# A change to a kernel

A Trainium2 kernel in Tile. Each change is traced through the code before it is run; then its result is given, and at the end why.

## The inputs

From the reference program:

~~~python
kernel_name = 'mk_macaron_d2_jaxref_r4_c1d1af'
~~~

The reference program's inputs, by name, type and shape:

~~~text
L0_attn_x: float32 [8, 1024, 256]
L0_attn_Wqkv_w: float32 [768, 256]
L0_attn_Wqkv_b: float32 [768]
L0_attn_out_w: float32 [256, 256]
L0_attn_out_b: float32 [256]
L0_attn_gamma_raw: float32 [16]
L0_ffn_w_gate: float32 [704, 256]
L0_ffn_w_up: float32 [704, 256]
L0_ffn_w_down: float32 [256, 704]
L1_attn_w_q: float32 [256, 256]
L1_attn_w_k: float32 [256, 256]
L1_attn_w_v: float32 [256, 256]
L1_attn_w_o: float32 [256, 256]
L1_attn_gate: float32 [16]
L1_attn_memories: float32 [4, 16, 16, 16]
L1_attn_memory_norms: float32 [4, 16, 16]
L1_ffn_W1: float32 [1024, 256]
L1_ffn_b1: float32 [1024]
L1_ffn_W2: float32 [256, 1024]
L1_ffn_b2: float32 [256]
~~~

## The kernel

This version passes the check below. Parts that the changes do not touch are left out, as marked.

~~~python
from contextlib import ExitStack
from types import SimpleNamespace
import concourse.bass as bass
import concourse.tile as tile
from concourse import mybir
from concourse.masks import make_identity
from concourse._compat import with_exitstack
F32 = mybir.dt.float32
F32R = mybir.dt.float32r
I32 = mybir.dt.int32
AF = mybir.ActivationFunctionType
ALU = mybir.AluOpType
AX = mybir.AxisListType
PSUM = bass.MemoryType.PSUM
P = 128
D = 256
H = 16
HD = 16
HT = 8
G = 4
TG = G * P
# ... lines 22 to 25 left out
FP4_LEAST = 1.25 * FP4_MAGIC
FP4_TIE = 1.0 + 2.0**-22
# ... lines 28 to 54 left out
):
    nc = tc.nc
    NB, S, _ = x.shape
    NG = NB * S // TG
    GB = S // TG
    CB = S // P
    NI = w_gate.shape[0]
    NM = memories.shape[0]
# ... lines 63 to 67 left out
    WP = 88
# ... lines 69 to 72 left out
    xn_pool = ctx.enter_context(tc.tile_pool(name="xn_pool", bufs=1))
    ln_pool = ctx.enter_context(tc.tile_pool(name="ln_pool", bufs=2))
# ... lines 75 to 78 left out
    raw = raw_stack.enter_context(tc.tile_pool(name="raw", bufs=1, side="right"))
# ... lines 80 to 87 left out
    X = []
# ... lines 89 to 111 left out
    mem_d = w_l1.tile([P, 2, NM, HD], F32, name="mem_d")
# ... lines 113 to 134 left out
    nc.gpsimd.affine_select(
        out=blk8, in_=ones[:, 0:HT], pattern=[[-HD, HT]], compare_op=ALU.is_ge, fill=0.0, base=0,
        channel_multiplier=1,
    )
    nc.gpsimd.affine_select(
        out=blk8, in_=blk8, pattern=[[HD, HT]], compare_op=ALU.is_ge, fill=0.0, base=HD - 1,
# ... lines 141 to 143 left out
    nc.vector.tensor_reduce(
        pm, blk8.rearrange("p (h e) -> p e h", e=2), AX.X, ALU.add
    )
    def order_keeper():
        last = {}
        def pin(ins):
            e = ins.ins.engine
            if e in last:
                tc.add_manual_dep(
                    ins.ins, last[e].name,
                    mybir.DependencyInfo(
                        mybir.DependencyClass.NoSync, mybir.DependencyReason.DATA
                    ),
                    reason="order",
                )
# ... lines 159 to 172 stand in the diff
                    r.bitcast(I32), va.bitcast(I32), -0.5, float(RSQRT_SEED), ALU.mult, ALU.add
# ... lines 174 to 180 stand in the diff
            pin(nc.vector.scalar_tensor_tensor(r, h, 1.5, r, ALU.add, ALU.mult))
        return seed, newton, newton, newton, newton
    def statistics(sizes, dues):
        mv = ln_pool.tile([P, NG * G, 2], F32, tag="ln_mv", name="ln_mv")
        lr = ln_pool.tile([P, NG * G], F32, tag="ln_r", name="ln_r")
        lb = ln_pool.tile([P, NG * G], F32, tag="ln_b", name="ln_b")
# ... lines 187 to 203 stand in the diff
            n, span = len(shares), due - begun
# ... lines 205 to 216 stand in the diff
                nc.scalar.activation(
                    dst[:, j, :], X[g][:, j, :], AF.Identity, bias=lb[:, n : n + 1]
# ... lines 219 to 241 stand in the diff
        lo = pool.tile([P, D], F32, tag="b_lo", name="b_lo")
        nc.vector.tensor_tensor(lo, b, hi.bitcast(F32), ALU.subtract)
        top = pool.tile([P, D], F32, tag="b_top", name="b_top")
        nc.vector.tensor_scalar(top, hi.bitcast(F32), ident[:, 0:1], None, ALU.mult)
        nc.vector.scalar_tensor_tensor(rows, lo, ident[:, 1:2], top, ALU.mult, ALU.add)
    def fp4_scale(v, pool, mul):
        vb = v.rearrange("p (b k) -> p b k", k=16)
        np_, nb, _ = vb.shape
        am = pool.tile([P, nb], F32, tag="q_am", name="q_am")[:np_]
        nc.vector.tensor_reduce(am, vb, AX.X, ALU.max, apply_absolute_value=True)
        sc = pool.tile([P, nb], F32, tag="q_sc", name="q_sc")[:np_]
        nc.vector.tensor_scalar(sc, am, -1.0 / 6.0, -1e-12, ALU.mult, ALU.min)
        rs = pool.tile([P, nb], F32, tag="q_rs", name="q_rs")[:np_]
        nc.vector.tensor_scalar(rs, sc, -FP4_TIE, None, ALU.mult)
        nc.vector.reciprocal(rs, rs)
        mul.tensor_tensor(vb, vb, rs[:, :, None].to_broadcast([np_, nb, 16]), ALU.mult)
        return sc
    def fp4_round(v, sc, pool, mul):
        vb = v.rearrange("p (b k) -> p b k", k=16)
        np_, nb, _ = vb.shape
        mg = pool.tile([P, nb * 16], F32, tag="q_mg", name="q_mg")[:np_]
        nc.scalar.activation(mg, v, AF.Abs, scale=FP4_MAGIC)
        nc.vector.scalar_tensor_tensor(v, mg, FP4_LEAST, v, ALU.max, ALU.add)
        nc.vector.scalar_tensor_tensor(v, mg, FP4_LEAST, v, ALU.max, ALU.subtract)
        mul.tensor_tensor(vb, vb, sc[:, :, None].to_broadcast([np_, nb, 16]), ALU.mult)
    def transpose_group(src, dst, psum, tag, both_act=False, pin=lambda ins: ins):
        for k in range(2):
            pt = psum.tile([P, TG], F32, tag=tag, name="pt")
            for j in range(G):
                pin(
                    nc.tensor.transpose(
                        pt[:, j * P : (j + 1) * P], src[:, j, k * P : (k + 1) * P], ident
                    )
                )
            if k == 0 or both_act:
                nc.scalar.copy(dst[:, k, :], pt)
            else:
                pin(nc.vector.tensor_copy(dst[:, k, :], pt))
    def fp4_first(xn, mg, pool):
        v = xn.rearrange("p t d -> p (t d)")
        vb = v.rearrange("p (b k) -> p b k", k=16)
# ... lines 283 to 299 stand in the diff
    with (
        tc.tile_pool(name="prep_ps", bufs=2, space=PSUM, side="right") as prep_ps,
        tc.tile_pool(name="prep_q", bufs=2, side="right") as prep_q,
    ):
        for q in range(2):
            parts = []
            for src, dst in ((wg_n, wg), (wu_n, wu)):
                half = src[:, 4 * q : 4 * q + 4, :].rearrange("p c k -> p (c k)")
                parts.append((src, dst, half, fp4_scale(half, prep_q, nc.gpsimd)))
            for src, dst, half, sc in parts:
                fp4_round(half, sc, prep_q, nc.gpsimd)
                for k in range(2):
                    pt = prep_ps.tile([P, 4, WP], F32, tag="pt", name="pt")
                    for c in range(4):
                        nc.tensor.transpose(
                            pt[:, c, :], src[:, 4 * q + c, k * P : (k + 1) * P], ident[:WP, :WP]
                        )
# ... lines 317 to 326 stand in the diff
        for i, (k0, kn) in enumerate(DCH):
            pt = ps.tile([P, D], F32, tag=tag, name="ptd")
            for c in range(2):
                nc.tensor.transpose(
                    pt[:kn, c * P : (c + 1) * P], wd_n[:, c, k0 : k0 + kn], ident
                )
            nc.scalar.copy(wd[:kn, i, :], pt[:kn, :])
# ... lines 334 to 355 left out
    def prep_decay(prep):
# ... lines 357 to 364 left out
        nc.vector.scalar_tensor_tensor(A0.lng, A0.lng, 0.0, ea, ALU.min, ALU.subtract)
# ... lines 366 to 389 left out
    def prep_ternary(w, raw_w, prep, ps, tag):
# ... lines 391 to 393 left out
        nc.vector.tensor_reduce(
            ab, raw_w.rearrange("p k n -> p (k n)"), AX.X, ALU.add, apply_absolute_value=True
# ... lines 396 to 400 left out
        nc.vector.reciprocal(rc, rc)
        for q in range(2):
# ... lines 403 to 407 left out
            nc.vector.scalar_tensor_tensor(
                w[:, part, :].rearrange("p k n -> p (k n)"), wf, 0.5, lo,
                ALU.is_gt, ALU.subtract,
            )
    memb = w_l1.tile([P, 2, NM, 2, HD], F32, name="memb")
# ... lines 413 to 416 left out
    def prep_memory(prep):
# ... lines 418 to 432 left out
                    nrm_d[:, c, m : m + 1], 1.0, ALU.mult, ALU.mult,
                )
        nc.scalar.activation(gsig, gsig, AF.Sigmoid)
        nc.vector.tensor_scalar(gneg, gsig, -1.0, 1.0, ALU.mult, ALU.add)
        nc.vector.tensor_copy(
# ... lines 438 to 444 stand in the diff
            ps_t = st.enter_context(tc.tile_pool(name="f0_pt", bufs=2, space=PSUM))
            ps_h = st.enter_context(tc.tile_pool(name="f0_ph", bufs=2, space=PSUM))
            ps_o = st.enter_context(tc.tile_pool(name="f0_po", bufs=1, space=PSUM))
# ... lines 448 to 456 stand in the diff
                xts[g] = xn
            def norm_scale(g):
                xn = xts[g]
                xts[g] = (xn, scale(xn.rearrange("p t d -> p (t d)"), lnp, NI + 88))
            def norm_turn(g):
                xn = xts[g][0] if g else xts[g]
                xt = lnp.tile([P, 2, TG], F32, tag="xt", name="xt")
                transpose_group(xn, xt, ps_t, "pt", both_act=True)
                xts[g] = xt
            def scale(v, pool, at):
                vb = v.rearrange("p (b k) -> p b k", k=16)
                _, nb, _ = vb.shape
                am, sp = qp[:, at : at + nb], qp[:, at + nb : at + 2 * nb]
                pin(nc.vector.tensor_reduce(am, vb, AX.X, ALU.max, apply_absolute_value=True))
                pin(nc.vector.tensor_scalar(sp, am, -1.0 / 6.0, -1e-12, ALU.mult, ALU.min))
                rs = pool.tile([P, nb], F32, tag="q_rs", name="q_rs")
                pin(nc.vector.tensor_scalar(rs, sp, -FP4_TIE, None, ALU.mult))
                pin(nc.vector.reciprocal(rs, rs))
                sc = pool.tile([P, nb], F32, tag="q_sc", name="q_sc")
                nc.scalar.copy(sc, sp)
                pin(
                    nc.gpsimd.tensor_tensor(
                        vb, vb, rs[:, :, None].to_broadcast([P, nb, 16]), ALU.mult
                    )
                )
                return sc
            def round_(parts):
                for v, sc, mg in parts:
                    nc.scalar.activation(mg, v, AF.Abs, scale=FP4_MAGIC)
                    for op in (ALU.add, ALU.subtract):
                        pin(
                            nc.vector.scalar_tensor_tensor(v, mg, FP4_LEAST, v, ALU.max, op)
                        )
                    vb = v.rearrange("p (b k) -> p b k", k=16)
                    pin(
                        nc.gpsimd.tensor_tensor(
                            vb, vb, sc[:, :, None].to_broadcast(list(vb.shape)), ALU.mult
                        )
                    )
            def x_part(g):
                xn, sc = xts[g]
                mg = lnp.tile([P, G * D], F32, tag="q_mg", name="q_mg", bufs=1)
                return xn.rearrange("p t d -> p (t d)"), sc, mg
            def hidden(i):
                g, j = divmod(i, G)
                xt = xts[g]
                h = hp.tile([P, NI], F32, tag="h", name="h")
                for q in range(2):
                    cols = slice(q * NHALF, (q + 1) * NHALF)
                    pg = ps_h.tile([P, NHALF], F32, tag="pg", name="pg", bufs=1)
                    pu = ps_h.tile([P, NHALF], F32, tag="pu", name="pu")
                    for w, ps in ((wg, pg), (wu, pu)):
                        for k in range(2):
                            nc.tensor.matmul(
                                ps,
                                lhsT=xt[:, k, j * P : (j + 1) * P],
                                rhs=w[:, k, cols],
                                start=(k == 0),
                                stop=(k == 1),
                            )
                    sg = hp.tile([P, NHALF], F32, tag="sg", name="sg")
                    nc.scalar.activation(sg, pg, AF.Silu)
                    pin(nc.vector.tensor_tensor(h[:, cols], sg, pu, ALU.mult))
                hs[i] = h
            def rounding(i):
                parts = []
                if i % G == 2 and i // G + 1 < NG:
                    parts.append(x_part(i // G + 1))
                if i:
                    parts.append((*hs[i - 1], qp[:, 0:NI]))
                round_(parts)
            def turn(i):
                h, _ = hs.pop(i)
                ht = hp.tile([P, len(DCH), P], F32, tag="ht", name="ht")
                pa = ps_t.tile([P, 4, P], F32, tag="pt", name="pt")
# ... lines 532 to 534 left out
                pb = ps_t.tile([P, 2, P], F32, tag="pt", name="pt")
# ... lines 536 to 540 left out
            def down(i):
                g, j = divmod(i, G)
                ht = hts.pop(i)
                po = ps_o.tile([P, D], F32, tag="po", name="po")
                for c, (_, kn) in enumerate(DCH):
                    nc.tensor.matmul(
                        po,
# ... lines 548 to 552 left out
                pin(
                    nc.vector.scalar_tensor_tensor(
                        X[g][:, j, :], po, 0.5, X[g][:, j, :], ALU.mult, ALU.add
                    )
                )
            def first(i):
# ... lines 559 to 561 left out
                if i < NG * G:
                    hidden(i)
                rounding(i)
                if i < NG * G:
                    hs[i] = (hs[i], scale(hs[i], hp, NI))
                if g + 1 < NG:
                    if j == 0:
                        norm(g + 1)
                    elif j == 1:
                        norm_scale(g + 1)
# ... lines 572 to 579 stand in the diff
                        raw_stack.close()
                        load_a0()
                    elif i == 5:
                        with tc.tile_pool(name="prep_a0", bufs=1) as prep:
                            prep_decay(prep)
                    elif i in (6, 9):
                        w_t, rows = ((w1, w1_t), (w2, w2_t))[i // 9]
                        pool = raw_w_stack.enter_context(tc.tile_pool(name="raw_w", bufs=1))
                        raw_w[0] = pool.tile(list(w_t.shape), F32, name="raw_w")
# ... lines 589 to 591 left out
                    elif i in (8, 11):
                        with tc.tile_pool(name="prep_f1", bufs=1) as prep:
                            prep_ternary((w1, w2)[i // 11], raw_w[0], prep, ps_o, "po")
                        raw_w_stack.close()
                    elif i == 12:
                        with tc.tile_pool(name="prep_m", bufs=1) as prep:
                            prep_memory(prep)
            n = NG * G
            for i in range(n + 3):
                if i <= n:
                    first(i)
                if 0 <= i - 2 < n:
# ... lines 604 to 610 stand in the diff
            tp = st.enter_context(tc.tile_pool(name="f1_t", bufs=4))
            ps_t = st.enter_context(tc.tile_pool(name="f1_pt", bufs=2, space=PSUM))
# ... lines 613 to 626 stand in the diff
                xn = xns.pop(g)
                xh = lnp.tile([P, 2, TG], F32R, tag="xh", name="xh")
                xl = lnp.tile([P, 2, TG], F32R, tag="xl", name="xl")
                for k in range(2):
                    pt = ps_t.tile([P, TG], F32, tag="pt", name="pt")
                    for j in range(G):
                        nc.tensor.transpose(
# ... lines 634 to 644 stand in the diff
                for f in range(NF):
                    ph = ps_h.tile([P, TG], F32, tag="ph", name="ph")
                    for k in range(2):
                        for xt in (xh, xl):
                            nc.tensor.matmul(
                                ph,
                                lhsT=w1[:, k, f * P : (f + 1) * P],
                                rhs=xt[:, k, :],
                                start=(k == 0 and xt is xh),
                                stop=(k == 1 and xt is xl),
                            )
# ... lines 656 to 664 stand in the diff
                for j in range(G):
                    po = ps_o.tile([P, D], F32, tag="po", name="po")
                    nc.tensor.matmul(po, lhsT=ones_r, rhs=b2_r, start=True, stop=False)
                    for f in range(NF):
                        for ht in (hh, hl):
                            nc.tensor.matmul(
                                po,
                                lhsT=ht[:, f, j * P : (j + 1) * P],
                                rhs=w2[:, f, :],
# ... lines 674 to 696 stand in the diff
        rows = slice(32 * r, 32 * r + 32)
        for m in range(2):
            pin(
                nc.tensor.matmul(
                    sc[:, m, :], lhsT=kt[rows, m, :], rhs=qz[rows, m], start=True, stop=True
                )
            )
    def weigh_score(pin, sc, weight, ap):
        at = ap.tile([P, 4, P], F32, tag="at", name="at")
        pin(
            nc.vector.tensor_tensor(
                at, sc.rearrange("p m (e t) -> p (m e) t", e=2), weight, ALU.mult
# ... lines 709 to 711 left out
    def spaced_values(pool):
        out = []
        for n in range(4):
            vz = pool.tile([P, HT, 3, HD], F32, name=f"vz_{n}")
            nc.gpsimd.memset(vz[:, :, 1, :], 0.0)
            out.append(vz)
        return out
    def state_products(pin, kd, vz, pst):
        for m in range(2):
            for r in range(4):
                pin(
                    nc.tensor.matmul(
                        pst[32 * r : 32 * r + 32, m],
# ... lines 725 to 730 left out
    def state_update(pin, pst, before, sp):
        after = sp.tile([P, 2, 2, HD], F32, tag="state", name="state")
        if before is None:
            pin(
                nc.vector.tensor_tensor(
                    after, pst, pm[:, None, :, None].to_broadcast([P, 2, 2, HD]), ALU.mult
                )
            )
        else:
            for e in range(2):
                pin(
                    nc.vector.scalar_tensor_tensor(
                        after[:, :, e, :], pst[:, :, e, :], pm[:, e : e + 1],
                        before[:, :, e, :], ALU.mult, ALU.add,
                    )
                )
        return after
    def recalled(pin, qs, before, py):
        for m in range(2):
            for r in range(4):
                rows = slice(32 * r, 32 * r + 32)
                pin(
                    nc.tensor.matmul(
                        py[rows, m, :],
                        lhsT=before[rows, m].rearrange("p e i -> p (e i)"),
# ... lines 756 to 761 left out
    def weighed(pin, vz, ats, py, begin):
        for m in range(2):
            for e in range(2):
                for r in range(4):
                    pair = vz[:, 4 * m + r].rearrange("p a i -> p (a i)")
                    pin(
                        nc.tensor.matmul(
                            py[32 * r : 32 * r + 32, m, :],
                            lhsT=pair[:, HD * e : HD * e + 2 * HD],
                            rhs=ats[r][:, 2 * m + e, :],
                            start=begin and m == 0 and e == 0,
# ... lines 773 to 775 left out
                    )
    def whole(pin, dst, parts):
        for n, (lhsT, rhs) in enumerate(parts):
            pin(
                nc.tensor.matmul(
# ... lines 781 to 787 stand in the diff
            ap = st.enter_context(tc.tile_pool(name="a0_at", bufs=8))
            sp = st.enter_context(tc.tile_pool(name="a0_s", bufs=3))
            vp = st.enter_context(tc.tile_pool(name="a0_v", bufs=1))
            ps_b = st.enter_context(tc.tile_pool(name="a0_pb", bufs=2, space=PSUM))
# ... lines 792 to 800 stand in the diff
                ln.normalize(xn, g)
                xns[g] = xn
            def norm_turn(g):
                xt = lnp.tile([P, 2, TG], F32, tag="xt", name="xt")
                transpose_group(xns.pop(g), xt, ps_b, "pb", both_act=True, pin=pin)
# ... lines 806 to 808 left out
                proj[g] = (xt, qz, qg, kt)
            def project(g, m, of_q, ps=ps_b, tag="pb"):
                xt, qz, qg, kt = proj[g]
                pp = ps.tile([P, TG], F32, tag=tag, name="pq" if of_q else "pk")
                lo = m * P if of_q else D + m * P
                whole(pin, pp, [(A0.wqkv[:, k, lo : lo + P], xt[:, k, :]) for k in range(2)])
# ... lines 815 to 824 left out
                def decayed():
                    pin(
                        nc.vector.scalar_tensor_tensor(
# ... lines 828 to 830 left out
                            A0.gq[:, m, None, :].to_broadcast([P, G, P]),
                            ALU.add,
# ... lines 833 to 835 left out
                later.append(decayed)
            def settle():
                for do in later:
                    do()
                later.clear()
            def keys(i):
                g, j = divmod(i, G)
                xt, _, _, kt = proj[g]
# ... lines 844 to 876 left out
            for i in range(n + 3):
# ... lines 878 to 886 left out
                if 0 <= a < n:
                    vz, kd = chunk[a]
                    _, qz, qg, kt = proj[a // G]
                    cols = slice(a % G * P, (a % G + 1) * P)
                    scs = []
                    for r in range(4):
                        sc = ps_s.tile([P, 2, 2 * P], F32, tag="sc", name="sc")
                        score_products(pin, kt[:, :, cols], qz[:, :, :, cols], sc, r)
                        scs.append(sc)
                if 0 <= b < n:
                    vz_b, ats, before, qg_b = chunk.pop(b)
                    py = ps_m.tile([P, 2, P], F32, tag="pm", name="py")
                    if before is not None:
                        cols = slice(b % G * P, (b % G + 1) * P)
                        recalled(pin, lambda m: qg_b[:, m, cols], before, py)
                    weighed(pin, vz_b, ats, py, before is None)
                    yt = cp.tile([P, 2, P], F32, tag="yt", name="yt")
                    nc.scalar.copy(yt, py)
                    ys[b] = yt
                if 0 <= a < n:
                    ats = [weigh_score(pin, scs[r], A0.dec[:, r], ap) for r in range(4)]
                    before = state.pop(a, None)
                    if kd is not None:
                        pst = ps_m.tile([P, 2, 2, HD], F32, tag="pm", name="pst")
                        state_products(pin, kd, vz, pst)
                        kept = None
                        if before is not None:
                            kept = sp.tile([P, 2, 2, HD], F32, tag="kept", name="kept")
                            pin(
                                nc.vector.tensor_tensor(
                                    kept, before,
                                    A0.gs[:, :, None, None].to_broadcast([P, 2, 2, HD]),
# ... lines 919 to 921 left out
                        state[i] = state_update(pin, pst, kept, sp)
                    chunk[a] = (vz, ats, before, qg)
                ahead = i < n and g + 1 < NG
                if ahead and j == 0:
                    norm_turn(g + 1)
                if i < n:
                    keys(i)
                    if ahead:
                        project(g + 1, j // 2, j % 2 == 0)
# ... lines 931 to 943 stand in the diff
                    whole(
                        pin, po,
                        [(ones_r, A0.ob2)] + [(yt[:, m, :], A0.ow[:, m, :]) for m in range(2)],
                    )
                    def added(po=po, xc=X[c // G][:, c % G, :]):
# ... lines 949 to 955 stand in the diff
            cp = st.enter_context(tc.tile_pool(name="a1_c", bufs=2))
            ap = st.enter_context(tc.tile_pool(name="a1_at", bufs=5))
            sp = st.enter_context(tc.tile_pool(name="a1_s", bufs=3))
            vp = st.enter_context(tc.tile_pool(name="a1_v", bufs=1))
            ps_s = st.enter_context(tc.tile_pool(name="a1_ps", bufs=4, space=PSUM))
            ps_n = st.enter_context(tc.tile_pool(name="a1_pn", bufs=1, space=PSUM))
# ... lines 962 to 971 stand in the diff
                xn = xn_pool.tile([P, G, D], F32, tag="xn", name="xn")
                ln.normalize(xn, g)
                xns[g] = xn
            def norm_turn(g, banks, both_act=True):
                xt = bp.tile([P, 2, TG], F32, tag="xt", name="xt")
                xn = xns.pop(g)
                for k in range(2):
                    pt = bank(banks[k], [P, TG], "pt")
                    for j in range(G):
                        pin(
                            nc.tensor.transpose(
                                pt[:, j * P : (j + 1) * P], xn[:, j, k * P : (k + 1) * P], ident
                            )
                        )
                    if k == 0 or both_act:
                        nc.scalar.copy(xt[:, k, :], pt)
                    else:
                        pin(nc.vector.tensor_copy(xt[:, k, :], pt))
                sq = bp.tile([P, 2, TG], F32, tag="sq", name="sq")
                sk = bp.tile([P, 2, TG], F32, tag="sk", name="sk")
                proj[g] = (xt, sq, sk)
            def project(g, m, of_q, pp):
                xt, sq, sk = proj[g]
                w, dst = (wq, sq) if of_q else (wkv, sk)
                whole(
                    pin, pp, [(w[:, k, m * P : (m + 1) * P], xt[:, k, :]) for k in range(2)]
# ... lines 998 to 1001 left out
                def elu():
                    pin(
                        nc.vector.scalar_tensor_tensor(
                            dst[:, m, :], pp, 0.0, ee, ALU.max, ALU.add
# ... lines 1006 to 1011 left out
            def running_sum(g, m):
                sk = proj[g][2]
                kc = lnp.tile([P, TG], F32, tag=f"kc_{m}", name="kc", bufs=1)
                pin(
                    nc.vector.tensor_tensor_scan(
                        kc, ones[:, 0:1].to_broadcast([P, TG]), sk[:, m, :],
                        0.0 if g % GB == 0 else carry[m], ALU.mult, ALU.add,
# ... lines 1019 to 1024 left out
            def divisors(g, pr):
                xt, sq, sk = proj[g]
# ... lines 1027 to 1044 left out
            def weigh(b):
# ... lines 1046 to 1049 left out
                wide = [P, 8, NM, 2]
# ... lines 1051 to 1074 left out
                def shares():
# ... lines 1076 to 1097 left out
            def keys(i):
                g, j = divmod(i, G)
                xt, sq, sk = proj[g][:3]
# ... lines 1101 to 1155 left out
            for i in range(n + 5):
# ... lines 1157 to 1159 left out
                if i == 0:
                    waiting = []
                    for u in range(min(GB + 1, NG)):
                        norm_turn(u, (2, 3), False)
                        if u < GB and u + 1 < NG:
                            xns[u + 1] = xn_pool.tile([P, G, D], F32, tag="xn", name="xn")
                        for v in range(G if u < GB else 1):
                            pp = ps_s.tile([P, TG], F32, tag="sc", name="pq" if v % 2 else "pk")
                            waiting.append((project(u, v // 2, v % 2 == 1, pp), u, v))
                            if u < GB and u + 1 < NG:
                                ln.normalize(xns[u + 1], u + 1, v)
                            if len(waiting) > 1 or u == GB:
                                elu, *at_ = waiting.pop(0)
# ... lines 1173 to 1175 left out
                        if u:
                            if waiting and waiting[0][1] == u - 1:
                                waiting.pop(0)[0]()
# ... lines 1179 to 1197 left out
                        scs[r] = ps_s.tile([P, 2, 2 * P], F32, tag="sc", name="sc")
                        score_products(pin, sk[:, :, cols], qz, scs[r], r)
                def remembered(r):
                    if 0 <= b < n:
                        pmos[r] = bank(r, [P, 2, NM * 2 * HD], "pmo")
                        memory_products(b, r, pmos[r])
                def weigh_one(r):
                    if 0 <= a < n:
                        ats[r] = weigh_score(
                            pin, scs[r], tri[:, None, :].to_broadcast([P, 4, P]), ap
# ... lines 1208 to 1221 left out
                if 0 <= b < n:
# ... lines 1223 to 1228 left out
                    nt = cp.tile([P, 2, P], F32, tag="nt", name="nt")
                    nc.scalar.copy(nt, py)
                    chunk[b] = (nt, mo, rw_b)
                if 0 <= a < n:
                    psd = bank(1, [P, 64 + NR + 32], "psd")
                    pst = psd[:, 0:64].rearrange("p (m e i) -> p m e i", m=2, e=2)
                    if kd is not None:
                        state_products(pin, kd, vz, pst)
                divide = j == 3 and t < NG
                if divide:
                    divisors(t, bank(3, [P, TG], "pr"))
                if 0 <= a < n:
                    rt = proj[a // G][3]
                    pin(
                        nc.tensor.transpose(
                            psd[:, 64 : 64 + NR + 32], rt[:, a % G * P : (a % G + 1) * P],
                            ident[: NR + 32, : NR + 32],
                        )
# ... lines 1247 to 1261 stand in the diff
                    mixing[2]()
                weigh_one(3)
                if 0 <= d < n:
                    y = ys.pop(d).rearrange("p (m h) i -> p m (h i)", m=2)
                    pt = bank(0 if divide else 3, [P, 2, P], "pyt")
                    for m in range(2):
                        pin(nc.tensor.transpose(pt[:, m, :], y[:, m, :], ident))
                    yt = cp.tile([P, 2, P], F32, tag="yt", name="yt")
                    nc.scalar.copy(yt, pt)
                    ys[d] = yt
# ... lines 1272 to 1278 stand in the diff
                    elif i % CB == 1:
                        mixing[3]()
                last = t + 1 if j == 3 else t
                elu = None
                if i < n and last < NG:
                    m, of_q = (j + 1) % 4 // 2, j % 2 == 0
                    elu = project(last, m, of_q, bank(2, [P, TG], "pq" if of_q else "pk"))
                    if not of_q:
                        held["sum"] = (last, m)
                if 0 <= c < n:
                    nt, mo_c, rw_c = chunk.pop(c)
# ... lines 1290 to 1292 left out
                    y = cp.tile([P, H, HD], F32, tag="y", name="y")
                    pin(
                        nc.vector.tensor_tensor(
                            y, pn.rearrange("p m (h i) -> p (m h) i", i=HD),
                            rw_c[:, NR:NQ, None].to_broadcast([P, H, HD]), ALU.mult,
# ... lines 1298 to 1300 left out
                    for m in range(NM):
                        nc.gpsimd.tensor_tensor(
                            yv, yv, mo_c[:, :, :, m, :].rearrange("p r c n -> p c r n"), ALU.add
# ... lines 1304 to 1308 left out
                if 0 <= a < n:
                    chunk[a] = (vz, [ats[r] for r in range(4)], before, rw)
                if 0 <= e < n:
                    yt = ys.pop(e)
                    po = bank(1, [P, D], "po")
                    whole(pin, po, [(yt[:, m, :], wo[:, m, :]) for m in range(2)])
                if i < n and i % CB == 0:
                    mixing[1](bank(0, [P, NR], "pl"))
                if i < n and j == 2 and t + 1 < NG:
                    norm_turn(t + 1, (3, 0))
                if i < n:
                    keys(i)
                if elu:
                    elu()
                if 0 <= e < n:
                    xe = X[e // G][:, e % G, :]
# ... lines 1325 to 1345 stand in the diff
    from concourse.bass_utils import run_bass_kernel_spmd
    def turned(name):
        return np.ascontiguousarray(np.asarray(inputs[name]).T)
    x = np.ascontiguousarray(inputs["L0_attn_x"])
    gamma = np.ascontiguousarray(inputs["L0_attn_gamma_raw"])
    given = {
# ... lines 1352 to 1357 left out
        "gamma_rep": np.repeat(gamma, HD),
# ... lines 1359 to 1375 left out
    for name, a in given.items():
        a = np.ascontiguousarray(a)
        arrays[f"in_{name}"] = a
        args[name] = nc.dram_tensor(
            f"in_{name}", a.shape, mybir.dt.from_np(a.dtype), kind="ExternalInput"
        ).ap()
    out = nc.dram_tensor("out_0", x.shape, F32, kind="ExternalOutput").ap()
# ... lines 1383 to 1386 left out
~~~

## The check

Each version is built for the chip and then run in the instruction-level simulator with its race detector on. The run must end, and the outputs must be finite and agree with the reference within bounds. A version can fail by a data race, a semaphore race, a deadlock, NaN or inf, wrong values, a read of memory that it has not written, or a refusal by the build. The simulator fills memory that was never written with NaN and refuses most reads of bytes that still belong to an earlier tile. Tile gives a tile its slot at its first write; tiles of one tag take their slots in the order in which the code first writes them, while other ready work may be reordered; a deadlock over slots is found when the kernel is built.

## Change 1, to the kernel above

~~~diff
--- before.py
+++ after.py
@@ -159,14 +159,15 @@
             last[e] = ins.ins
             return ins
         return pin
-    def tile_stats(xt, mv, pin):
+    pin = order_keeper()
+    def tile_stats(xt, mv):
         st = ln_pool.tile([P, 6], F32, tag="ln_s1", name="ln_s1")
         pin(nc.vector.bn_stats(out=st, in_=xt))
         pin(nc.vector.bn_aggr(out=mv, in_=st))
     def norm_terms(mv, r, b):
         n = mv.shape[1]
         va = ln_pool.tile([P, n], F32, tag="ln_va", name="ln_va", bufs=1)
-        def seed(pin):
+        def seed():
             pin(nc.vector.tensor_scalar(va, mv[:, :, 1], LN_EPS, None, ALU.add))
             pin(
                 nc.vector.tensor_scalar(
@@ -174,7 +175,7 @@
                 )
             )
             pin(nc.vector.tensor_scalar(b, mv[:, :, 0], -1.0, None, ALU.mult))
-        def newton(pin):
+        def newton():
             h = ln_pool.tile([P, n], F32, tag="ln_h", name="ln_h")
             pin(nc.vector.scalar_tensor_tensor(h, r, -0.5, va, ALU.mult, ALU.mult))
             pin(nc.vector.tensor_tensor(h, h, r, ALU.mult))
@@ -187,17 +188,20 @@
         def work(g0, size):
             out = []
             for n in range(G * g0, G * (g0 + size)):
-                out.append(lambda pin, n=n: tile_stats(X[n // G][:, n % G, :], mv[:, n, :], pin))
+                out.append(lambda n=n: tile_stats(X[n // G][:, n % G, :], mv[:, n, :]))
             n = slice(G * g0, G * (g0 + size))
             terms = []
-            def term(k, pin):
+            def term(k):
                 if not terms:
                     terms.extend(norm_terms(mv[:, n, :], lr[:, n], lb[:, n]))
-                terms[k](pin)
-            return out + [lambda pin, k=k: term(k, pin) for k in range(5)]
+                terms[k]()
+            return out + [lambda k=k: term(k) for k in range(5)]
         first, plan = [], {}
         begun = g0 = 0
         for size in sizes:
+            size = min(size, NG - g0)
+            if size <= 0:
+                break
             shares, due = work(g0, size), dues[g0]
             if due <= begun:
                 first += shares
@@ -205,12 +209,9 @@
             for u in range(begun, due):
                 plan[u] = shares[(u - begun) * n // span : (u + 1 - begun) * n // span]
             begun, g0 = due, g0 + size
-        def start():
-            for share in first:
-                share(lambda ins: ins)
-        def advance(u, pin=lambda ins: ins):
+        def advance(u):
             for share in plan.get(u, ()):
-                share(pin)
+                share()
         def normalize(dst, g, only=None):
             for j in range(G) if only is None else (only,):
                 n = G * g + j
@@ -219,23 +220,29 @@
                 )
                 nc.scalar.activation(dst[:, j, :], dst[:, j, :], AF.Copy, scale=lr[:, n : n + 1])
         return SimpleNamespace(
-            mv=mv, lr=lr, start=start, advance=advance, normalize=normalize
+            mv=mv, lr=lr, first=first, advance=advance, normalize=normalize
         )
     NT = NG * G
     PLANS = {
-        "fp4": ((1, 1, 4, 4, 4, 2), [max(0, G * (g - 1)) for g in range(NG)]),
-        "decay": ((1, 1, 2, 4, 4, 4), [max(0, G * g - 5) for g in range(NG)]),
-        "ternary": ((1, 1, 2, 4, 4, 4), list(range(NG))),
+        "fp4": ((2, 4, 4, 4, 2), [max(0, G * (g - 1)) for g in range(NG)]),
+        "decay": ((2, 2, 4, 4, 4), [max(0, G * g - 5) for g in range(NG)]),
+        "ternary": ((2, 2, 4, 4, 4), [max(0, g - 1) for g in range(NG)]),
         "memory": (
-            (1, 1, 1, 2, 2, 3, 4, 2), [max(0, G * (g - GB) - 3) for g in range(NG)]
+            (GB + 1, 2, 3, 4, NG), [max(0, G * (g - GB) - 3) for g in range(NG)]
         ),
     }
-    def begin(kind):
-        ln = statistics(*PLANS[kind])
-        ln.start()
-        xn = xn_pool.tile([P, G, D], F32, tag="xn", name="xn")
-        ln.normalize(xn, 0)
-        return ln, xn
+    begun = {}
+    def begin(kind, left):
+        if kind not in begun:
+            ln = statistics(*PLANS[kind])
+            begun[kind] = [ln, list(ln.first)]
+        ln, shares = begun[kind]
+        for _ in range(-(-len(shares) // left)):
+            shares.pop(0)()
+        if left == 1:
+            xn = xn_pool.tile([P, G, D], F32, tag="xn", name="xn")
+            ln.normalize(xn, 0)
+            begun[kind] = (ln, xn)
     def bias_rows(b, rows, pool):
         hi = pool.tile([P, D], F32R, tag="b_hi", name="b_hi")
         nc.vector.tensor_copy(hi, b)
@@ -283,17 +290,19 @@
         nb = G * D // 16
         wide = [P, nb, 16]
         am = pool.tile([P, nb], F32, tag="q0_am", name="q_am")
-        nc.vector.tensor_reduce(am, vb, AX.X, ALU.max, apply_absolute_value=True)
+        pin(nc.vector.tensor_reduce(am, vb, AX.X, ALU.max, apply_absolute_value=True))
         sc = pool.tile([P, nb], F32, tag="q0_sc", name="q_sc")
-        nc.vector.tensor_scalar(sc, am, -1.0 / 6.0, -1e-12, ALU.mult, ALU.min)
+        pin(nc.vector.tensor_scalar(sc, am, -1.0 / 6.0, -1e-12, ALU.mult, ALU.min))
         rs = pool.tile([P, nb], F32, tag="q0_rs", name="q_rs")
-        nc.vector.tensor_scalar(rs, sc, -FP4_TIE, None, ALU.mult)
-        nc.vector.reciprocal(rs, rs)
+        pin(nc.vector.tensor_scalar(rs, sc, -FP4_TIE, None, ALU.mult))
+        pin(nc.vector.reciprocal(rs, rs))
         nc.gpsimd.tensor_tensor(vb, vb, rs[:, :, None].to_broadcast(wide), ALU.mult)
         nc.scalar.activation(mg, v, AF.Abs, scale=FP4_MAGIC)
-        for op in (ALU.add, ALU.subtract):
-            nc.vector.scalar_tensor_tensor(v, mg, FP4_LEAST, v, ALU.max, op)
-        nc.gpsimd.tensor_tensor(vb, vb, sc[:, :, None].to_broadcast(wide), ALU.mult)
+        def round_it():
+            for op in (ALU.add, ALU.subtract):
+                pin(nc.vector.scalar_tensor_tensor(v, mg, FP4_LEAST, v, ALU.max, op))
+            nc.gpsimd.tensor_tensor(vb, vb, sc[:, :, None].to_broadcast(wide), ALU.mult)
+        return round_it
     wg = w_f0.tile([P, 2, NI], F32, name="wg")
     wu = w_f0.tile([P, 2, NI], F32, name="wu")
     wd = w_f0.tile([P, len(DCH), D], F32, name="wd")
@@ -317,10 +326,10 @@
                     nc.scalar.copy(
                         dst[:, k, q * NHALF : (q + 1) * NHALF], pt.rearrange("p c n -> p (c n)")
                     )
-    first_begun = begin("fp4")
+    begin("fp4", 1)
     fp4_first(
-        first_begun[1], raw.tile([P, G * D], F32, tag="q0_mg", name="q_mg"), raw
-    )
+        begun["fp4"][1], raw.tile([P, G * D], F32, tag="q0_mg", name="q_mg"), raw
+    )()
     def prep_down(ps, tag):
         for c in range(2):
             fp4_round(wd_n[:, c, :], fp4_scale(wd_n[:, c, :], raw, nc.vector), raw, nc.gpsimd)
@@ -438,7 +447,7 @@
             gsr.rearrange("p r c e -> p c r e"),
             gsig.rearrange("p (c r e) -> p c r e", c=2, e=2),
         )
-    def ffn_fp4(prepare, begun, bridge):
+    def ffn_fp4(prepare, after):
         with ExitStack() as st:
             lnp = st.enter_context(tc.tile_pool(name="f0_ln", bufs=2))
             hp = st.enter_context(tc.tile_pool(name="f0_h", bufs=3))
@@ -448,9 +457,8 @@
             ps_q = st.enter_context(tc.tile_pool(name="f0_pq", bufs=1, space=PSUM))
             xts, hs, hts = {}, {}, {}
             raw_w_stack, raw_w = ExitStack(), {}
-            ln, xts[0] = begun
+            ln, xts[0] = begun.pop("fp4")
             qp = ps_q.tile([P, 1024], F32, name="qp")
-            pin = order_keeper()
             def norm(g):
                 xn = xn_pool.tile([P, G, D], F32, tag="xn", name="xn")
                 ln.normalize(xn, g)
@@ -572,8 +580,8 @@
                     elif j == 3:
                         norm_turn(g + 1)
                 ln.advance(i)
-                if i == NT - 3:
-                    bridge()
+                if NT - 18 <= i < NT - 2:
+                    begin(after, NT - 2 - i)
                 if prepare:
                     if i == 0:
                         prep_down(ps_t, "pt")
@@ -604,7 +612,7 @@
                     turn(i - 2)
                 if 0 <= i - 3 < n:
                     down(i - 3)
-    def ffn_ternary(last, begun, bridge):
+    def ffn_ternary(last, after=None):
         with ExitStack() as st:
             lnp = st.enter_context(tc.tile_pool(name="f1_ln", bufs=2))
             hp = st.enter_context(tc.tile_pool(name="f1_h", bufs=2))
@@ -613,14 +621,16 @@
             ps_h = st.enter_context(tc.tile_pool(name="f1_ph", bufs=4, space=PSUM))
             ps_o = st.enter_context(tc.tile_pool(name="f1_po", bufs=2, space=PSUM))
             xns, xts, hs = {}, {}, {}
-            ln, xns[0] = begun
+            ln, xns[0] = begun.pop("ternary")
             def norm(g):
                 xn = xn_pool.tile([P, G, D], F32, tag="xn", name="xn")
                 for j in range(G):
                     n = G * g + j
-                    nc.vector.tensor_scalar(
-                        xn[:, j, :], X[g][:, j, :], ln.mv[:, n, 0:1], ln.lr[:, n : n + 1],
-                        ALU.subtract, ALU.mult,
+                    pin(
+                        nc.vector.tensor_scalar(
+                            xn[:, j, :], X[g][:, j, :], ln.mv[:, n, 0:1], ln.lr[:, n : n + 1],
+                            ALU.subtract, ALU.mult,
+                        )
                     )
                 xns[g] = xn
             def norm_turn(g):
@@ -634,11 +644,13 @@
                             pt[:, j * P : (j + 1) * P], xn[:, j, k * P : (k + 1) * P], ident
                         )
                     nc.scalar.copy(xh[:, k, :], pt)
-                    nc.vector.tensor_tensor(
-                        xl[:, k, :], pt, xh[:, k, :].bitcast(F32), ALU.subtract
+                    pin(
+                        nc.vector.tensor_tensor(
+                            xl[:, k, :], pt, xh[:, k, :].bitcast(F32), ALU.subtract
+                        )
                     )
                 xts[g] = (xh, xl)
-            def hidden(g):
+            def hidden(g, between):
                 xh, xl = xts.pop(g)
                 hh = hp.tile([P, NF, TG], F32R, tag="hh", name="hh")
                 hl = hp.tile([P, NF, TG], F32R, tag="hl", name="hl")
@@ -656,9 +668,13 @@
                     hf = tp.tile([P, TG], F32, tag="hf", name="hf")
                     nc.scalar.activation(hf, ph, AF.Gelu, bias=b1c[:, f : f + 1])
                     nc.scalar.copy(hh[:, f, :], hf)
-                    nc.vector.tensor_tensor(
-                        hl[:, f, :], hf, hh[:, f, :].bitcast(F32), ALU.subtract
-                    )
+                    pin(
+                        nc.vector.tensor_tensor(
+                            hl[:, f, :], hf, hh[:, f, :].bitcast(F32), ALU.subtract
+                        )
+                    )
+                    if f < len(between):
+                        between[f]()
                 hs[g] = (hh, hl)
             def down(g):
                 hh, hl = hs.pop(g)
@@ -674,23 +690,29 @@
                                 start=False,
                                 stop=(f == NF - 1 and ht is hl),
                             )
-                    nc.vector.scalar_tensor_tensor(
-                        X[g][:, j, :], po, 0.5, X[g][:, j, :], ALU.mult, ALU.add
+                    pin(
+                        nc.vector.scalar_tensor_tensor(
+                            X[g][:, j, :], po, 0.5, X[g][:, j, :], ALU.mult, ALU.add
+                        )
                     )
                     if last and g == NG - 1:
                         nc.sync.dma_start(out=out_v[g][:, j, :], in_=X[g][:, j, :])
                 if last and g < NG - 1:
                     nc.sync.dma_start(out=out_v[g], in_=X[g])
             for g in range(NG + 2):
+                between = []
                 if g < NG:
                     norm_turn(g)
-                    ln.advance(g)
                     if g + 1 < NG:
-                        norm(g + 1)
-                    elif bridge:
-                        bridge()
+                        between.append(lambda: norm(g + 1))
+                    between.append(lambda: ln.advance(g))
+                    if after and g >= NG - 6:
+                        between.append(lambda: begin(after, NG - g))
                 if 0 <= g - 1 < NG:
-                    hidden(g - 1)
+                    hidden(g - 1, between)
+                else:
+                    for do in between:
+                        do()
                 if 0 <= g - 2 < NG:
                     down(g - 2)
     def score_products(pin, kt, qz, sc, r):
@@ -781,7 +803,7 @@
                     dst, lhsT=lhsT, rhs=rhs, start=n == 0, stop=n == len(parts) - 1
                 )
             )
-    def attn_decay(begun, bridge):
+    def attn_decay(after):
         with ExitStack() as st:
             lnp = st.enter_context(tc.tile_pool(name="a0_ln", bufs=2))
             cp = st.enter_context(tc.tile_pool(name="a0_c", bufs=2))
@@ -792,9 +814,8 @@
             ps_s = st.enter_context(tc.tile_pool(name="a0_ps", bufs=4, space=PSUM))
             ps_m = st.enter_context(tc.tile_pool(name="a0_pm", bufs=2, space=PSUM))
             xns, proj, state, chunk, ys = {}, {}, {}, {}, {}
-            ln, xns[0] = begun
+            ln, xns[0] = begun.pop("decay")
             vzs = spaced_values(vp)
-            pin = order_keeper()
             later = []
             def norm(g):
                 xn = xn_pool.tile([P, G, D], F32, tag="xn", name="xn")
@@ -931,13 +952,15 @@
                     if j == 3 and g + 2 < NG:
                         norm(g + 2)
                     ln.advance(i)
-                if i == n - 4:
-                    bridge()
-                if i == n - 2:
+                if n - 16 <= i < n - 4:
+                    begin(after, n - 4 - i)
+                if i == n - 3:
                     mg = lnp.tile([P, 2, TG], F32, tag="kt", name="mg")
-                    fp4_first(
-                        bridged["fp4"][1], mg.rearrange("p k n -> p (k n)"), cp
-                    )
+                    round_it = fp4_first(
+                        begun["fp4"][1], mg.rearrange("p k n -> p (k n)"), cp
+                    )
+                if i == n - 1:
+                    round_it()
                 if 0 <= c < n:
                     yt = ys.pop(c)
                     po = ps_m.tile([P, D], F32, tag="pm", name="po")
@@ -949,7 +972,7 @@
                         pin(nc.vector.tensor_tensor(xc, po, xc, ALU.add))
                     later.insert(0, added)
             settle()
-    def attn_memory(begun, bridge):
+    def attn_memory(after):
         with ExitStack() as st:
             lnp = st.enter_context(tc.tile_pool(name="a1_ln", bufs=2))
             bp = st.enter_context(tc.tile_pool(name="a1_b", bufs=GB + 2))
@@ -962,10 +985,9 @@
             xns, proj, sums, mix, state, chunk, ys = {}, {}, {}, {}, {}, {}, {}
             ksum, carry = {}, {}
             vzs = spaced_values(vp)
-            ln, xns[0] = begun
+            ln, xns[0] = begun.pop("memory")
             NR = 4 * 2 * NM * 2
             NQ = NR + H
-            pin = order_keeper()
             def bank(n, shape, name):
                 return ps_n.tile(shape, F32, tag=f"b{n}", name=name)
             def norm(g):
@@ -1247,15 +1269,15 @@
                     )
                     before = state.pop(a, None)
                     if kd is not None:
-                        after = sp.tile([P, 2, 2, HD], F32, tag="state", name="state")
+                        grown = sp.tile([P, 2, 2, HD], F32, tag="state", name="state")
                         for e_ in range(2):
                             nc.scalar.activation(
-                                after[:, :, e_, :], pst[:, :, e_, :], AF.Copy,
+                                grown[:, :, e_, :], pst[:, :, e_, :], AF.Copy,
                                 scale=pm[:, e_ : e_ + 1],
                             )
                         if before is not None:
-                            nc.gpsimd.tensor_tensor(after, after, before, ALU.add)
-                        state[i] = after
+                            nc.gpsimd.tensor_tensor(grown, grown, before, ALU.add)
+                        state[i] = grown
                     rw = cp.tile([P, NQ], F32, tag="rw", name="rw", bufs=4)
                     pin(nc.vector.reciprocal(rw, psd[:, 64 : 64 + NQ]))
                 if i < n and i % CB == 1:
@@ -1272,7 +1294,7 @@
                 if "sum" in held:
                     running_sum(*held.pop("sum"))
                 if i < n:
-                    ln.advance(i, pin)
+                    ln.advance(i)
                     if i % CB == 0:
                         mixing = weigh(i // CB)
                         mixing[0]()
@@ -1325,21 +1347,16 @@
                     pin(nc.vector.tensor_tensor(xe, po, xe, ALU.add))
                 if i < n and j == 1 and t + 1 < NG:
                     norm(t + 1)
-                if i == n - 2:
-                    bridge()
-    bridged = {}
-    def bridge(kind):
-        def go():
-            bridged[kind] = begin(kind)
-        return go
-    ffn_fp4(True, first_begun, bridge("decay"))
-    attn_decay(bridged["decay"], bridge("fp4"))
+                if n - 14 <= i < n - 2:
+                    begin(after, n - 2 - i)
+    ffn_fp4(True, "decay")
+    attn_decay("fp4")
     a0_stack.close()
-    ffn_fp4(False, bridged["fp4"], bridge("ternary"))
+    ffn_fp4(False, "ternary")
     f0_stack.close()
-    ffn_ternary(False, bridged["ternary"], bridge("memory"))
-    attn_memory(bridged["memory"], bridge("ternary"))
-    ffn_ternary(True, bridged["ternary"], None)
+    ffn_ternary(False, "memory")
+    attn_memory("ternary")
+    ffn_ternary(True)
 def kernel(**inputs):
     import numpy as np
     import concourse.bacc as bacc
~~~

### Trace

1. Hunks in order.
- One global `pin = order_keeper()` replaces the per-phase keepers. `tile_stats`, `seed`, `newton` and the shares always use it.
- `statistics` clamps `size`, drops `start`, exposes `first`. `PLANS` sizes and the ternary dues change.
- `begin(kind, left)` spreads the `first` shares over several trips. At `left == 1` it writes `xn` (xn_pool, bufs=1).
- `fp4_first` is pinned and returns `round_it`.
- `ffn_fp4`: `begin` over 16 trips.
- `ffn_ternary`: VectorE ops pinned; `norm`, `ln.advance` and `begin` move into `hidden` through `between`.
- `attn_decay`: `begin` over 12 trips, `fp4_first` at n-3 (was n-2), `round_it` at n-1; `mg` keeps tag "kt".
- `attn_memory`: `after` renamed `grown`, `begin` over 12 trips.
- No PSUM tile, dtype or semaphore is added.

2. Numbers. The old sizes sum to 16 with no clamp, so NG = 16 fits and NT = n = 64. GB is `S // TG`. The old memory plan has three leading ones. With GB = 2 the dues are 0,0,0,1, but `due <= begun` tests only batch heads, so GB is not fixed by this. It is kept symbolic.

3. Coverage of the plans. fp4: 2+4+4+4+2 = 16. decay and ternary: 2+2+4+4+4 = 16. memory: GB+1, 2, 3, 4, then NG clamped to the rest. `begin` at `left == 1` pops `ceil(len/1)`, all that remain, before `ln.normalize(xn, 0)`. For 13 shares over 16 trips: one each from left = 16 down, and the list is empty at left = 3. `-(-0 // left)` is 0 thereafter.

4. Are the terms ready before each norm?
- fp4: heads 0, 2, 6, 10, 14 have dues 0, 4, 20, 36, 52. `norm(g+1)` runs at i = 4g, so `norm(2)` is at i = 4, after plan[0..3]; `norm(6)` is at i = 20, after plan[4..19]. `norm(1)` at i = 0 is in `first`.
- decay: dues of heads 2, 4, 8, 12 are 3, 11, 27, 43. `norm(g+2)` at i = 4g+3 gives 3, 11, 27, 43, each after plan[due-1].
- ternary: heads 2, 4, 8, 12 have dues 1, 3, 7, 11. Order is now `norm(g+1)` then `ln.advance(g)`. Trip 0: norm(1), advance(0) finishes groups 2-3. Trip 1: norm(2). Trip 3: norm(4) after plan[1], plan[2]. Trip 11: norm(12) after plan[7..10]. The `- 1` in the dues pays for the swap.
- memory: head GB+1 has due 1, and `first` holds groups 0..GB, of which the i = 0 block normalises 1..GB. The dues formula is unchanged; `norm(t+1)` sits at the end of a trip, after `ln.advance(i)`.

5. Do early statistics read X before the running phase has finished it? Only groups in `first` are read.
- `ffn_fp4`: begin starts at i = 46 and reads tiles 0..7. `down(i-3)` finished tile 7 at i = 10.
- `attn_decay`: starts at i = 48, tiles 0..7, long added.
- `attn_memory`: starts at i = 50, tiles 0..7.
- `ffn_ternary`: starts at g = 10, reading groups 0..GB over trips 10..15. `down(g-2)` has traced groups up to 7 before trip 10's `hidden`. With GB ≤ 7 every read group is final. With GB = 8: 41 shares, 7 per trip, so group 8 (shares 32..35) comes at trip 14 or 15, after down(8) at trip 10. GB = 16 would fail, but the old plan contradicts it: group 1.. batches with all dues 0 would all be in `first` at trip 15, before down(14), and that version passes.

6. The closures. `lambda: norm(g + 1)` binds `g` late, but `hidden(g - 1, between)` has its own local `g` and runs in the same trip, so the loop value is current. `between` has at most 3 entries, run while `f < len(between)` inside `range(NF)`. NF is left out; at trip 10 the third entry is `begin`, needing NF ≥ 3. `ph` has four slots and the FFN is over D = 256, so the printed code points to more than two blocks without stating it. At trip 15 the list is [advance, begin(after, 1)]. `begun` is popped at each phase's entry, so a second "fp4" or "ternary" starts fresh. `begun` inside `statistics` is assigned there and stays local. The rename to `grown` keeps `after` a string for `begin`.

7. Slots of ln_pool under one VectorE chain. `ln_mv`, `ln_r`, `ln_b` have two slots: the running phase holds one, the next takes the other, freed when the phase before ended. `ln_va` has one slot, written in `seed` and read by four `newton` calls. Can two batches interleave on it? That would deadlock: the new seed pinned ahead of an old newton.
- `ffn_fp4` last batch: plan[36..51], 13 shares, seed is share 8, last newton at u = 51. The new seed is share 8 of 13, trip 46+8 = 54.
- `attn_decay`: plan ends at 42; begin starts at 48.
- `ffn_ternary`: plan ends at 10, and `advance(10)` precedes `begin` in `between`.
- `attn_memory`: heads GB+1, +3, +6, +10; last due 37, so plan ends at 36; begin starts at 50.
Every old newton is traced before the new seed.

8. The `xn` slot (bufs=1). `left == 1` falls at NT-3 in `ffn_fp4` (as before; `norm_turn(15)` was at i = 59), at n-5 = 59 in decay (`norm_turn(15)` at i = 56), at g = 15 after `norm_turn(15)`, and at n-3 = 61 in memory, where the last `norm_turn(t+1)` comes at j = 2 of an earlier group provided t runs ahead of i // G; `t` is left out, but `project(last...)` uses t+1 at j = 3 for later keys, so it leads. In ternary, `norm(g+1)` follows `norm_turn(g)`, whose transposes release the slot.

9. `mg` on tag "kt", two slots, at i = 61. `kt(14)` is read by `score_products` for a ≤ 59. `state[i]` is set while handling a, so a = i-1 and the last read is at i = 60. `keys(i)` reads `kt(14)` only to i = 59. So the slot's readers are traced before the `Abs` write at 61; `kt(15)` holds the other slot. `round_it` at 63 reads `mg` and `sc` (tag q0_sc, allocated once) and pool `lnp` is still open. `xn` is read next by `norm_turn(0)` of the following phase, after the GpSimd multiply.

10. The pins. Each edge points from a later traced instruction to an earlier one, so data edges and pins alone form no cycle. Lines 878-886 are left out. In ternary, `hl` at f = 0 precedes `norm(g+1)`, which follows `xl(g)`; `hh`, `hl`, `xh`, `xl` slots (two each) are released by matmuls traced earlier. `ln_va`, `ln_h` add no bytes for the memory batch: with GB = 2 it holds at most 4 groups, as in the old plans.

11. Weighing. No fault follows from the printed lines. The riskiest new access is `mg` on tag "kt" at `if i == n - 3`, closed by the last `kt(14)` read at i = 60; next is the single `ln_va` slot, closed by trip 54 coming after 51. The remaining exposure is a slot deadlock from the global chain in unseen lines, or NF < 3. The forecast is a pass.

Verdict before the run: it passes the check (chance of passing: 80 in 100).

### Result

The version passed the check. It also gave the right result on a Trainium2 chip.

## Why change 1 passed

A near version read memory that it had not written, or went out of bounds:

~~~text
RuntimeError: Attempt to read data for sbuf tensor ln_mv_13226 (id: 1758) accessed memory that's potentially conflicting with
  - ln_mv_3522 (line 185, id: 545)
~~~

From that version to this one:

~~~diff
--- before.py
+++ after.py
@@ -227,5 +227,5 @@
         "fp4": ((2, 4, 4, 4, 2), [max(0, G * (g - 1)) for g in range(NG)]),
         "decay": ((2, 2, 4, 4, 4), [max(0, G * g - 5) for g in range(NG)]),
-        "ternary": ((2, 2, 4, 4, 4), list(range(-1, NG - 1))),
+        "ternary": ((2, 2, 4, 4, 4), [max(0, g - 1) for g in range(NG)]),
         "memory": (
             (GB + 1, 2, 3, 4, NG), [max(0, G * (g - GB) - 3) for g in range(NG)]
~~~

The fragile place is the ternary plan in `statistics`. The change moves `ln.advance(g)` behind `norm(g + 1)`, so each due must come one trip earlier, and the head batch must still land in `first`. The rule comes from the code: after each batch, `begun, g0 = due, g0 + size` makes that due the start of the next batch's `range(begun, due)`.

With `[max(0, g - 1) for g in range(NG)]` the head due is 0. The batch of groups 2 and 3 has due 1, `span` 1, and all 13 shares go into `plan[0]`, which `ln.advance(0)` runs before `norm(2)` in trip 1.

The near version has `list(range(-1, NG - 1))`. Its head due is -1, so `begun` becomes -1 and `span` is 2. `plan[-1]` takes `shares[0:6]` and `plan[0]` takes `shares[6:13]`. No trip calls `advance(-1)`, so `tile_stats` never writes `mv[:, n, :]` for n = 8 to 13.

The first reader is likely `seed`, through `mv[:, :, 1]`; the message names no instruction. It does name `ln_mv_13226` against `ln_mv_3522`: tag "ln_mv" has two slots, so the unwritten rows still belong to an earlier phase's tile. On a chip those rows would give six tiles stale statistics (not run).

The trace in hindsight. Step 4 decided it: ternary dues 1, 3, 7, 11, "Trip 0: norm(1), advance(0) finishes groups 2-3". It never named the clamp `max(0, ...)`, which keeps `begun` at 0; it credited only the `- 1`.

Step 5 holds in "GB = 16 would fail, but the old plan contradicts it": with every due 0, `begin` at g = 15 of the old code would read groups 13 to 15 before `down` finished them, and that version passes.

Steps 2, 6, 8 and 9 rested on inferred NG, NF, `t` and `a`. Step 6 is false in "needing NF ≥ 3", and step 11 repeats it: with NF = 2 the third entry of `between` is skipped in trips 10 to 14, but at trip 15 `begin(after, 1)` is the second entry and runs every share. The pass settles only NF ≥ 2, the `kt` slot for `mg` and the pin-chain deadlock doubt.

To carry over. When a schedule of dues is shifted earlier, check the first value too: every key written into `plan` must be one that some trip passes to `advance`, or those shares are dropped without an error.
